# A change to a kernel

A Trainium2 kernel in raw Bass. Each change is traced through the code before it is run; then its result is given, and at the end why.

## The inputs

From the reference program:

~~~python
kernel_name = 'mk_sandwich_d1_jaxref_r4_b61a87'
_drawn_inputs = setup_inputs
def setup_inputs(seed: int=0):
    np.random.seed(seed)
    _w = jnp.asarray
    def _L0_attn_setup():
        import jax, jax.numpy as jnp
        import numpy as np
        N_IN = 256
        KSIZE = 31
        PAD_L = 30
        HEADS = 16
        key = jax.random.key(seed)
        k1, k2 = jax.random.split(key)
        B, T, C = (2, 512, N_IN)
        x = jax.random.normal(k1, (B, T, C), dtype=jnp.float32)
        w_lin = jax.random.normal(k2, (HEADS * KSIZE, C), dtype=jnp.float32) * (1.0 / np.sqrt(C))
        return {'x': x, 'w_lin': w_lin}
    _L0_attn_in = _L0_attn_setup()
    def _L0_ffn_setup():
        import jax, jax.numpy as jnp
        import numpy as np
        HIDDEN = 256
        MOE_FF = 128
        SHARED_FF = 704
        NUM_EXPERTS = 16
        TOP_K = 2
        NORM_TOPK = True
        key = jax.random.key(seed)
        ks = jax.random.split(key, 8)
        s = 0.02
        return {'layer_input': jax.random.normal(ks[0], (1, 512, HIDDEN), dtype=jnp.float32), 'gate_w': jax.random.normal(ks[1], (NUM_EXPERTS, HIDDEN), dtype=jnp.float32) * s, 'w_gate_up': jax.random.normal(ks[2], (NUM_EXPERTS, HIDDEN, 2 * MOE_FF), dtype=jnp.float32) * s, 'w_down': jax.random.normal(ks[3], (NUM_EXPERTS, MOE_FF, HIDDEN), dtype=jnp.float32) * s, 'shared_w_gate': jax.random.normal(ks[4], (SHARED_FF, HIDDEN), dtype=jnp.float32) * s, 'shared_w_up': jax.random.normal(ks[5], (SHARED_FF, HIDDEN), dtype=jnp.float32) * s, 'shared_w_down': jax.random.normal(ks[6], (HIDDEN, SHARED_FF), dtype=jnp.float32) * s, 'shared_gate_w': jax.random.normal(ks[7], (1, HIDDEN), dtype=jnp.float32) * s}
    _L0_ffn_in = _L0_ffn_setup()
    _d = {'L0_attn_x': _L0_attn_in['x'], 'L0_attn_w_lin': _L0_attn_in['w_lin'], 'L0_ffn_gate_w': _L0_ffn_in['gate_w'], 'L0_ffn_w_gate_up': _L0_ffn_in['w_gate_up'], 'L0_ffn_w_down': _L0_ffn_in['w_down'], 'L0_ffn_shared_w_gate': _L0_ffn_in['shared_w_gate'], 'L0_ffn_shared_w_up': _L0_ffn_in['shared_w_up'], 'L0_ffn_shared_w_down': _L0_ffn_in['shared_w_down'], 'L0_ffn_shared_gate_w': _L0_ffn_in['shared_gate_w']}
    _x0 = _d['L0_attn_x']
    _d['L0_attn_x'] = jax.random.normal(jax.random.fold_in(jax.random.key(seed), 1), (4, 2048, 256), dtype=_x0.dtype)
    del _x0
    return _d
def setup_inputs(seed=0):
    import zlib
    import numpy as np
    out = dict(_drawn_inputs(seed))
    spreads = {}
    factors = {}
    for name, (base, spread) in spreads.items():
        noise = np.random.default_rng([zlib.crc32(name.encode()), seed]).standard_normal(out[name].shape)
        drawn = base * np.exp(spread * noise) if base else spread * noise
        out[name] = jnp.asarray(drawn.astype(out[name].dtype))
    for name, factor in factors.items():
        out[name] = (out[name] * factor).astype(out[name].dtype)
    return out
~~~

## The kernel

This version passes the check below. Parts that the changes do not touch are left out, as marked.

~~~python
from contextlib import ExitStack
import concourse.bass as bass
from concourse import mybir
F32 = mybir.dt.float32
F32R = mybir.dt.float32r
BF16 = mybir.dt.bfloat16
U32 = mybir.dt.uint32
I32 = mybir.dt.int32
ALU = mybir.AluOpType
ACT = mybir.ActivationFunctionType
AX = mybir.AxisListType
P = 128
BATCH, SEQ, C = 4, 2048, 256
T = BATCH * SEQ
HEADS, KS, HC = 16, 31, 16
CC = C // P
J = 32
HALVES = 2
NB = T // J // HALVES
# ... lines 20 to 22 left out
MW = SLOT_C + HS
CB = 8
NCH = NB // CB
NT = T // P
FF, E, MF = 704, 16, 128
FT = 6
FL = FF - (FT - 1) * P
GW = 18
# ... lines 31 to 33 left out
NBK = NBLK + 1
EPS = 1e-5
def wait_apart(eng, passed, sem, value):
    eng.wait_ge(sem, value)
    eng.sem_inc(passed, 1)
def build_program(nc, x, xp, wd, gw, wsh, wdn, we, out):
# ... lines 40 to 46 left out
    with ExitStack() as ctx:
        def sb(name, shape, dt=F32):
            return ctx.enter_context(nc.sbuf_tensor(name, shape, dt))
# ... lines 50 to 53 left out
        logits = sb("logits", [P, NT, GW])
# ... lines 55 to 59 left out
        pb = [ctx.enter_context(nc.psum_tensor(f"bank{i}", [P, 512], F32)) for i in range(8)]
        top = TopTwo(nc, logits, sb, ctx.enter_context(nc.semaphore("top_step")))
        low = Area(ctx, nc, "low_parts", 4 * (CC * 2 * FF + FT * C))
        split = [sb("gh", [P, CC, 2 * FF], F32R), low.put("gl", [P, CC, 2 * FF], F32R, 0),
                 sb("dh", [P, FT, C], F32R), low.put("dl", [P, FT, C], F32R, 4 * CC * 2 * FF)]
        raw = low.put("graw", [P, CC, 2 * FF], F32, 0), low.put("draw", [P, FT, C], F32, 4 * CC * 2 * FF)
        attention(nc, x, xp, wd, gw, wsh, wdn, split, raw, xn_d, yn_d, ynt_d, x2_d, ident, ones, neg_half, eps, logits, top, pb)
# ... lines 67 to 73 left out
        with ExitStack() as inner:
# ... lines 75 to 78 left out
            route_and_share(nc, sems, we, split, parts, eh, el, xg, xg_in, turned, ynt_d, yn_d, logits, slots, share, shgate, ids,
                            block_expert, ident, ones, top, so, s_kept, sh_d, pb)
            experts(nc, eh, el, xg, xg_in, x_full, ids, first_d, yn_d, yg_d, ident, ones, block_expert, pb)
        shared_and_combine(nc, sems, split, turned, ynt_d, x2_d, yg_d, s_kept, sh_d, neg_half, eps, slots, share, shgate, out, pb)
class Area:
    def __init__(self, ctx, nc, name, size):
        self.nc, self.start = nc, -(-nc.sbuf_base // 32) * 32
        ctx.enter_context(nc.sbuf_tensor(name, [P, size // 4 + 8], F32))
    def put(self, name, shape, dt, at):
        return self.nc.alloc_sbuf_tensor_at(name, shape, dt, offset=self.start + at)
class TopTwo:
    EARLY = NT - 8
    def __init__(self, nc, logits, sb, s_step):
        self.nc, self.logits, self.s_step, self.steps = nc, logits, s_step, 0
# ... lines 93 to 96 left out
    def done(self, ve, ins):
        self.steps += 1
        ins.then_inc(self.s_step, 1)
# ... lines 100 to 103 left out
    def find(self, ve, lo, hi, pick, rest):
        v, n = self.nc.vector, hi - lo
        lg = self.logits[:, lo:hi, 0:E]
        rv = self.rev[:, None, :].to_broadcast([P, n, E])
        for k in range(TOPK):
            src = lg if k == 0 else rest[:]
            best, which = self.best[:, k, lo:hi], self.which[:, k, lo:hi]
            self.done(ve, v.tensor_reduce(best, src, AX.X, ALU.max))
            self.done(ve, v.tensor_tensor(pick[:], src, self.over_experts(best, n), ALU.is_equal))
            self.done(ve, v.tensor_tensor(pick[:], pick[:], rv, ALU.mult))
            self.done(ve, v.tensor_reduce(which, pick[:], AX.X, ALU.max))
            if k == 0:
                self.done(ve, v.tensor_tensor(pick[:], rv, self.over_experts(which, n), ALU.is_equal))
                self.done(ve, v.scalar_tensor_tensor(rest[:], pick[:], -3e38, lg, ALU.mult, ALU.add))
# ... lines 118 to 132 left out
def attention(nc, x, xp, wd, gw, wsh, wdn, split, raw, xn_d, yn_d, ynt_d, x2_d, ident, ones, neg_half, eps, logits, top, pb):
# ... lines 134 to 136 left out
    with ExitStack() as ctx:
        def sb(name, shape, dt=F32):
            return ctx.enter_context(nc.sbuf_tensor(name, shape, dt))
        def sem(name):
            return ctx.enter_context(nc.semaphore(name))
# ... lines 142 to 150 left out
        shift = sb("shift", [P, 2, 2])
# ... lines 152 to 160 left out
        rs = sb("rs", [P, 2, HEADS])
        av = sb("av", [P, 2, 2, C])
        st2 = sb("st2", [P, 2, 2, 6])
        mv2 = sb("mv2", [P, 2, 4, 2])
# ... lines 165 to 171 stand in the diff
        spare = ew[:].rearrange("p a b g k r -> p (a b g k r)")
        pick = spare[:, 0:top.EARLY * E].rearrange("p (t e) -> p t e", e=E)
        rest = spare[:, top.EARLY * E:2 * top.EARLY * E].rearrange("p (t e) -> p t e", e=E)
        gh, gl, dh, dl = split
        graw, draw = raw
        zero = sb("zero", [P, C])
        names = """ve_passed sp_passed w_in0 w_in1 w_hi w_lo zeros consts ident_ok places_ok gw_in padded
            x_in0 x_in1 st_ok mv_ok var_ok dev_ok norm_ok xn_ok xn_out0 xn_out1
# ... lines 180 to 192 stand in the diff
            for j in range(2):
                taps_step(0, NPR + j)
                product_step(0, j - 2)
            for i in range(NCH - 3):
                product_step(0, i)
            for i in range(NCH - 3, NCH + 7):
                product_step(0, i)
                taps_step(1, i - NCH - 1)
# ... lines 201 to 205 left out
            for i in range(NCH + 7):
                product_step(1, i)
        def at(h, i, f):
            if 0 <= i < 16:
                f(h * 16 + i)
        @block.sync
        def _(sp):
# ... lines 213 to 220 left out
            def load_xs(n):
# ... lines 222 to 225 left out
                if n % NCH == 0:
                    for k in range(2):
                        wait_apart(sp, s["sp_passed"], s[f"xn_out{k}"], (n // NCH + 1) * (NPR * 16))
                sp.wait_ge(s["pso_full"], n + 1)
                start = n // NCH * (2 * (NBB + 1)) + n % NCH * CB + n % NCH // (NCH // 2)
# ... lines 231 to 234 left out
            def load_xr(n):
                sp.wait_ge(s["x2_ok"], n * 2 + 2)
                sp.dma_start(xr[:, n % 2], x_nat[bass.ds(n * 2, 2)].rearrange("t p c -> p t c")).then_inc(s[f"xr_in{n % 2}"], 16)
            def store_x2(n):
                sp.wait_ge(s["x2_ok"], n * 2 + 6)
                sp.dma_start(x2_d[bass.ds(n * 2, 2)].rearrange("t p c -> p t c"), x2[:, n % 2]).then_inc(s[f"x2_out{n % 2}"], 16)
# ... lines 241 to 243 left out
            def store_ynt(n):
                sp.wait_ge(s["ynt_ok"], n * 2 + 2)
                sp.dma_start(ynt_d[bass.ds(n * 2, 2)].rearrange("n p c t -> p n c t"), ynt[:, n % 2]).then_inc(s[f"ynt_out{n % 2}"], 16)
            def taps_step(h, i):
                at(h, i + 4, load_x)
                at(h, i + 2, store_xn)
                if h == 0 and i == 0:
                    sp.dma_start(gws[:], gw).then_inc(s["gw_in"], 16)
                    sp.wait_ge(s["zeros"], 1)
                    for a in range(BATCH):
                        sp.dma_start(xn_d[a, 0], zero[0:J, 0:C]).then_inc(s["padded"], 16)
# ... lines 255 to 261 left out
            for q in range(2):
                for name in ("x2_out", "yn_out", "ynt_out"):
                    sp.wait_ge(s[f"{name}{q}"], HALVES * NCH * 8)
        @block.gpsimd
        def _(po):
# ... lines 267 to 275 stand in the diff
                if i == 0:
                    nc.gpsimd.memset(xbd[:, 0], 0.0).then_inc(s["places_ok"], 1)
                if i == 1:
                    nc.gpsimd.memset(xbd[:, 1], 0.0).then_inc(s["places_ok"], 1)
                if i == 2:
# ... lines 281 to 287 stand in the diff
                    part = slice(32 * k, 32 * k + 32)
                    po.wait_ge(s["norm_ok"], i + 4)
                    nc.gpsimd.memset(xbd[part, :, :, SLOT_C + k:SLOT_C + k + 1, :], 1.0).then_inc(s["places_ok"], 1)
                    nc.gpsimd.affine_select(out=mask[part, 0], in_=mask[part, 0], compare_op=ALU.is_ge, fill=0.0, base=-2,
                                            pattern=[[-1, J]], channel_multiplier=1).then_inc(s["places_ok"], 1)
                    nc.gpsimd.affine_select(out=mask[part, 1], in_=mask[part, 1], compare_op=ALU.is_ge, fill=0.0, base=0,
                                            pattern=[[1, J]], channel_multiplier=-1).then_inc(s["places_ok"], 1)
                    po.wait_ge(s["places_ok"], 5 + 4 * k)
                    nc.gpsimd.affine_select(out=mask[part, 1], in_=mask[part, 1], compare_op=ALU.is_ge, fill=0.0, base=J - 2,
                                            pattern=[[-1, J]], channel_multiplier=1).then_inc(s["places_ok"], 1)
# ... lines 298 to 308 stand in the diff
                scales(n, n % 2, mv, rstd, shift, "", 0, 2)
            def scales23(h, i):
                if i < NCH:
                    po.wait_ge(s["mv2_ok"], (h * NCH + i) * 2 + 2)
                if i >= 2:
                    po.wait_ge(s["mv3_ok"], (h * NCH + i - 2) * 2 + 2)
                scales(h * (NCH + 2) + i, i % 2, mv2, rstd2, shift2, 2, 0 if i < NCH else 2, 4 if i >= 2 else 2)
            def residual(n):
                q = n % 2
                po.wait_ge(s[f"xr_in{q}"], n // 2 * 16 + 16)
                if n > 1:
                    po.wait_ge(s[f"x2_out{q}"], n // 2 * 16)
                    po.wait_ge(s["yn_ok"], n * 2 + 2)
                for t in range(2):
                    po.wait_ge(s["z_ok"], n * 2 + t + 1)
                    nc.gpsimd.tensor_tensor(x2[:, q, t], av[:, q, t], xr[:, q, t], ALU.add).then_inc(s["x2_ok"], 1)
            def taps_step(h, i):
# ... lines 326 to 328 left out
                if h == 0 and 9 <= i < 13:
                    part = slice((i - 9) % 2 * FF, (i - 9) % 2 * FF + FF)
                    po.wait_ge(s["g_hi"], i - 8)
                    nc.gpsimd.tensor_tensor(gl[:, (i - 9) // 2, part], graw[:, (i - 9) // 2, part],
                                            gh[:, (i - 9) // 2, part].bitcast(F32), ALU.subtract)
                if h == 0 and 13 <= i < 16:
                    po.wait_ge(s["g_hi"], i - 8)
                    nc.gpsimd.tensor_tensor(dl[:, 2 * i - 26:2 * i - 24], draw[:, 2 * i - 26:2 * i - 24],
                                            dh[:, 2 * i - 26:2 * i - 24].bitcast(F32), ALU.subtract)
            def product_step(h, i):
                at(h, i - 2, residual)
                if 0 <= i - 1 < NCH + 2:
                    scales23(h, i - 1)
            po.sem_inc(s["x2_ok"], 4)
            flow(taps_step, product_step)
        @block.vector
        def _(ve):
            for name, credit in (("xtl_ok", 2), ("sub_ok", 4), ("av_ok", 4)):
                ve.sem_inc(s[name], credit)
            def spread(n):
# ... lines 349 to 354 left out
                for u in range(2):
# ... lines 356 to 358 left out
                    nc.vector.tensor_tensor(
# ... lines 360 to 362 left out
                        ALU.subtract).then_inc(s["sub_ok"], 1)
            def low(n):
                ve.wait_ge(s["xth_ok"], n * 2 + 2)
                for u in range(2):
                    nc.vector.tensor_tensor(xtl[:, n % 2, u], psx[u], xth[:, n % 2, u].bitcast(F32),
                                            ALU.subtract).then_inc(s["xtl_ok"], 1)
            def moments(n):
                q = n % 2
                ve.wait_ge(s[f"x_in{q}"], n // 2 * 16 + 16)
                for u in range(2):
                    nc.vector.bn_stats(st[:, q, u], xt[:, q, u]).then_inc(s["st_ok"], 1)
                for u in range(2):
                    wait_apart(ve, s["ve_passed"], s["st_ok"], n * 2 + u + 1)
                    nc.vector.bn_aggr(mv[:, q, u], st[:, q, u]).then_inc(s["mv_ok"], 1)
            def masked(n):
                h, i, q = n // NCH, n % NCH, n % 2
                if i == 0:
                    ve.wait_ge(s["probs_ok"], (h + 1) * J)
                if n == 0:
                    wait_apart(ve, s["ve_passed"], s["places_ok"], PLACES)
                ve.wait_ge(s["pso_full"], n + 1)
                for g in range(NG):
                    nc.vector.tensor_tensor(
                        am[:, q, g],
                        probs[:, bass.ds(i * CB, CB), g, None, :].to_broadcast([P, CB, 2, J]),
                        mask[:, None].to_broadcast([P, CB, 2, J]), ALU.mult).then_inc(s["am_ok"], 1)
            def divided(n):
                q = n % 2
                for t in range(2):
                    m = n * 2 + t
                    pv = pso[q][t][:, 0:NG * MW].rearrange("p (g w) -> p g w", g=NG)
                    ve.wait_ge(s["pso_full"], n + 3)
                    nc.vector.reciprocal(rs[:, t].rearrange("p (k g) -> p g k", g=NG),
                                         pv[:, :, SLOT_C:MW]).then_inc(s["rs_ok"], 1)
                    ve.wait_ge(s["rs_ok"], m + 1)
                    nc.vector.tensor_tensor(
                        av[:, q, t].rearrange("p (k g r) -> p g k r", k=HS, g=NG),
                        pv[:, :, 0:SLOT_C].rearrange("p g (k r) -> p g k r", k=HS),
                        rs[:, t].rearrange("p (k g) -> p g k", g=NG)[:, :, :, None].to_broadcast([P, NG, HS, HC]),
                        ALU.mult).then_inc(s["av_ok"], 1)
                for t in range(2):
                    m = n * 2 + t
                    ve.wait_ge(s["av_ok"], m + 5)
                    nc.vector.bn_stats(st2[:, q, t], av[:, q, t]).then_inc(s["st2_ok"], 1)
                for t in range(2):
# ... lines 408 to 421 stand in the diff
                at(h, i + 3, moments)
                if h == 0 and i == -2:
                    for c in range(CC):
                        ve.wait_ge(s["w_hi"], c + 1)
                        nc.vector.tensor_tensor(wl[:, c], wraw[:, c], wh[:, c].bitcast(F32), ALU.subtract).then_inc(s["w_lo"], 1)
# ... lines 427 to 433 stand in the diff
            top.find(ve, 0, top.EARLY, pick, rest)
        @block.scalar
        def _(act):
            for c in range(CC):
                act.dma_start(wraw[:, c], wd[:, c]).then_inc(s[f"w_in{c}"], 16)
            act.preload_act_table(ACT.Exp)
            for name, credit in (("xn_ok", 4), ("yn_ok", 4), ("lg_ok", 2)):
                act.sem_inc(s[name], credit)
            def weights_high(c):
                act.wait_ge(s[f"w_in{c}"], 16)
                nc.scalar.activation(wh[:, c], wraw[:, c], ACT.Copy).then_inc(s["w_hi"], 1)
            def normal(n):
# ... lines 446 to 449 left out
                for u in range(2):
                    nc.scalar.activation(xn[:, q, u], xt[:, q, u], ACT.Identity,
                                         scale=rstd[:, q, u:u + 1], bias=shift[:, q, u:u + 1]).then_inc(s["xn_ok"], 1)
            def high(n):
                for u in range(2):
# ... lines 455 to 457 left out
                    nc.scalar.activation(xth[:, n % 2, u], psx[u], ACT.Copy).then_inc(s["xth_ok"], 1)
# ... lines 459 to 462 left out
            def keep(n):
                if n == NPR:
                    act.wait_ge(s["am_ok"], NCH * NG)
                for u in range(2):
                    act.wait_ge(s["pse_full"], n * 2 + u + 5)
                    nc.scalar.activation(probs[:, :, :, bass.ds(n % NPR * 2 + u, 1)].rearrange("p b g j -> p g b j"),
                                         pse[u][:].rearrange("p (g b j) -> p g b j", g=NG, j=1),
                                         ACT.Copy).then_inc(s["probs_ok"], 1)
            def put_logits(n):
# ... lines 472 to 478 stand in the diff
                for t in range(2):
                    nc.scalar.activation(av[:, q, t], av[:, q, t], ACT.Identity, scale=rstd2[:, q, t:t + 1],
                                         bias=shift2[:, q, t:t + 1]).then_inc(s["z_ok"], 1)
            def normal2(n):
                q = n % 2
                act.wait_ge(s["norm2_ok"], n // NCH * (NCH + 2) + n % NCH + 3)
                if n > 1:
                    act.wait_ge(s[f"yn_out{q}"], n // 2 * 16)
                for t in range(2):
                    nc.scalar.activation(yn[:, q, t], x2[:, q, t], ACT.Identity, scale=rstd2[:, q, 2 + t:3 + t],
                                         bias=shift2[:, q, 2 + t:3 + t]).then_inc(s["yn_ok"], 1)
            def turned(n):
# ... lines 491 to 493 left out
                for t in range(2):
                    act.wait_ge(s["psy_full"], n * 2 + 2)
                    nc.scalar.activation(ynt[:, q, t], psy[t].rearrange("p (c t) -> p c t", c=CC), ACT.Copy
                                         ).then_inc(s["ynt_ok"], 1)
            def taps_step(h, i):
# ... lines 499 to 506 left out
                if h == 0 and 0 <= i < 4:
                    part = slice(i % 2 * FF, i % 2 * FF + FF)
                    act.dma_start(graw[:, i // 2, part], wsh[:, i // 2, part]).then_inc(s["g_in"], 16)
                if h == 0 and 4 <= i < 7:
                    act.dma_start(draw[:, 2 * i - 8:2 * i - 6], wdn[:, 2 * i - 8:2 * i - 6]).then_inc(s["g_in"], 16)
                if h == 0 and i == 8:
                    act.wait_ge(s["g_in"], 7 * 16)
                if h == 0 and 8 <= i < 12:
                    part = slice(i % 2 * FF, i % 2 * FF + FF)
                    nc.scalar.activation(gh[:, i // 2 - 4, part], graw[:, i // 2 - 4, part], ACT.Copy).then_inc(s["g_hi"], 1)
                if h == 0 and 12 <= i < 15:
# ... lines 518 to 524 stand in the diff
            flow(taps_step, product_step)
        @block.tensor
        def _(pe):
            for name, credit in (("psl_full", 4), ("pse_full", 4), ("pso_full", 2)):
                pe.sem_inc(s[name], credit)
            pe.wait_ge(s["ident_ok"], 1)
            def turn_x(n):
                if n == NPR:
                    pe.wait_ge(s["av_ok"], (NCH - 1) * 2 + 4)
                for u in range(2):
# ... lines 535 to 537 left out
                    for c in range(CC):
                        ins = nc.tensor.transpose(psx[u][:, c * P:(c + 1) * P], xn[:, n % 2, u, c * P:(c + 1) * P], ident[:])
                    ins.then_inc(s["psx_full"], 1)
            def taps(n):
                q = n % 2
                if n == NPR:
                    pe.wait_ge(s["av_ok"], NCH * 2 + 4)
                for u in range(2):
# ... lines 546 to 549 left out
                    for c in range(CC):
                        if n == 0:
                            pe.wait_ge(s["w_lo"], c + 1)
                        for a, w in ((xth, wh), (xth, wl), (xtl, wh)):
                            ins = nc.tensor.matmul(psl[q][u][:], a[:, q, u, c * P:(c + 1) * P],
# ... lines 555 to 557 left out
                    ins.then_inc(s["psl_full"], 1)
            def turn_e(n):
                for u in range(2):
                    pe.wait_ge(s["exp_ok"], n * 2 + u + 1)
                    for g in range(NG):
                        ins = nc.tensor.transpose(pse[u][:, g * P:(g + 1) * P],
                                                  ew[:, n % 2, u, g].rearrange("p k r -> p (k r)"), ident[:])
                    ins.then_inc(s["pse_full"], 1)
            def products(n, t):
# ... lines 567 to 569 left out
                for g in range(NG):
                    pe.wait_ge(s["am_ok"], n * NG + g + 1)
                    for side in range(2):
                        for b in range(CB // 2):
                            e = t * (CB // 2) + b
                            ins = nc.tensor.matmul(pso[q][t][J * b:J * b + J, g * MW:(g + 1) * MW],
                                                   am[:, q, g, e, side], xbd[:, q, e + side, :, g],
                                                   start=(g == 0 and side == 0), stop=(g == NG - 1 and side == 1),
                                                   skip_group_check=True)
                if t == 1:
                    ins.then_inc(s["pso_full"], 1)
            def turn_yn(n):
# ... lines 582 to 588 stand in the diff
            def router(n):
# ... lines 590 to 598 stand in the diff
                at(h, i - 2, turn_e)
# ... lines 600 to 608 stand in the diff
FIRST = 6
LATER = CHUNKS - FIRST
class Shared:
    SEMS = "yt_in0 yt_in1 yh_ok yl_ok gu_full sg_ok hf_ok hh_ok hl_ok dn_full".split()
    def __init__(self, ctx, nc, name, sems, split, turned, ynt_d, shgate, pb):
        def sb(n, shape, dt=F32):
            return ctx.enter_context(nc.sbuf_tensor(name + n, shape, dt))
        self.nc, self.ynt_d, self.shgate, self.pb = nc, ynt_d, shgate, pb
        self.gh, self.gl, self.dh, self.dl = split
# ... lines 618 to 630 left out
    def split_high(self, act, n):
        act.wait_ge(self.s[f"yt_in{n % 2}"], n // 2 * 16 + 16)
        self.nc.scalar.activation(self.yh[:, n % 2].rearrange("p c (t n) -> p t c n", t=4), self.yt[:, n % 2], ACT.Copy
                                  ).then_inc(self.s["yh_ok"], 1)
    def silu(self, act, n, m):
        f, k, g = self.size(m), m % 2, (m + FT * n) % 4
        act.wait_ge(self.s["gu_full"], n * FT + m + 1)
        self.nc.scalar.activation(self.sg[0:f, k], self.pb[2 * k][0:f, :], ACT.Silu).then_inc(self.s["sg_ok"], 1)
        act.wait_ge(self.s["hf_ok"], n * FT + m + 1)
        self.nc.scalar.activation(self.hh[0:f, g], self.hf[0:f, k], ACT.Copy).then_inc(self.s["hh_ok"], 1)
    def leave(self, act, n, to):
        act.wait_ge(self.s["dn_full"], n + 1)
        for t in range(4):
            o, done = to(t)
            bank, part = self.result(n, t)
            self.nc.scalar.activation(o, self.pb[bank][:, None, part], ACT.Copy,
                                      scale=self.shgate[:, n * 4 + t:n * 4 + t + 1]).then_inc(done, 1)
    def split_low(self, ve, n):
        ve.wait_ge(self.s["yh_ok"], n + 1)
        self.nc.vector.tensor_tensor(self.yl[:, n % 2].rearrange("p c (t n) -> p t c n", t=4), self.yt[:, n % 2],
                                     self.yh[:, n % 2].bitcast(F32).rearrange("p c (t n) -> p t c n", t=4),
                                     ALU.subtract).then_inc(self.s["yl_ok"], 1)
    def gated(self, ve, n, m):
        f, k = self.size(m), m % 2
        ve.wait_ge(self.s["sg_ok"], n * FT + m + 1)
        up = self.pb[2 * k + 1][:] if m < FT - 1 else self.pb[2 * k][FL:2 * FL, :]
        self.nc.vector.tensor_tensor(self.hf[0:f, k], self.sg[0:f, k], up, ALU.mult).then_inc(self.s["hf_ok"], 1)
    def inner_low(self, ve, n, m):
# ... lines 659 to 661 left out
        self.nc.vector.tensor_tensor(low, self.hf[0:f, k], self.hh[0:f, g].bitcast(F32), ALU.subtract
                                     ).then_inc(self.s["hl_ok"], 1)
    def gate_up(self, pe, n, m):
# ... lines 665 to 669 left out
        for half in range(2 if m < FT - 1 else 1):
            col = (2 * m + half) * P
            j = 0
            for c in range(CC):
                for w, y in ((self.gh, self.yh), (self.gh, self.yl), (self.gl, self.yh)):
                    ins = self.nc.tensor.matmul(self.pb[2 * k + half][:], w[:, c, col:col + P], y[:, n % 2, c, :],
                                                start=(j == 0), stop=(j == 5))
                    j += 1
        ins.then_inc(self.s["gu_full"], 1)
    def down(self, pe, n, m):
# ... lines 680 to 684 left out
        for t in range(4):
            bank, part = self.result(n, t)
            o = self.pb[bank][:, part]
            for j, (a, w) in enumerate(terms):
                ins = self.nc.tensor.matmul(o, a[:, g, t * P:(t + 1) * P], w[:, m, :],
                                            start=(m == 0 and t % 2 == 0 and j == 0), stop=(m == FT - 1 and j == 1),
                                            skip_group_check=True)
        if m == FT - 1:
            ins.then_inc(self.s["dn_full"], 1)
    def products(self, pe, lo, hi, between):
        self.gate_up(pe, lo, 0)
        self.gate_up(pe, lo, 1)
        for n in range(lo, hi):
            for m in range(FT):
                if m + 2 < FT:
                    self.gate_up(pe, n, m + 2)
                elif n + 1 < hi:
# ... lines 702 to 717 left out
def route_and_share(nc, sems, we, split, parts, eh, el, xg, xg_in, turned, ynt_d, yn_d, logits, slots, share, shgate, ids,
                    block_expert, ident, ones, top, so, s_kept, sh_d, pb):
# ... lines 720 to 722 left out
    with ExitStack() as ctx:
        def sb(name, shape, dt=F32):
            return ctx.enter_context(nc.sbuf_tensor(name, shape, dt))
# ... lines 726 to 747 left out
        def by_tile(name, at, dt=F32):
# ... lines 749 to 755 left out
        at = by_tile("at", half_h + 4096)
# ... lines 757 to 763 left out
        names = """so_ok e_in0 e_in1 e_hi e_lo iota_ok below_ok gap_ok exp_ok both_ok sums_ok cs_ok bcol_ok turn_ok
            listed_ok taken_ok ids_ok""".split()
        s = {n: ctx.enter_context(nc.semaphore("r_" + n)) for n in names}
        sh = Shared(ctx, nc, "s_", sems, split, turned, ynt_d, shgate, pb)
# ... lines 768 to 789 left out
        def _(po):
# ... lines 791 to 793 left out
            po.wait_ge(s["below_ok"], 1)
# ... lines 795 to 798 left out
            po.wait_ge(s["ids_ok"], 1)
# ... lines 800 to 802 left out
        def _(act):
            act.preload_act_table(ACT.Exp)
            nc.scalar.activation(ones_r[:], ones[:], ACT.Copy)
            act.wait_ge(s["below_ok"], 2)
            nc.scalar.activation(below_r[:], below[:], ACT.Copy).then_inc(s["below_ok"], 1)
# ... lines 808 to 810 left out
            nc.scalar.activation(zs[:], logits[:, :, E], ACT.Exp, scale=-1.0).then_inc(s["exp_ok"], 1)
# ... lines 812 to 816 left out
            for n in range(FIRST):
                for m in range(FT):
# ... lines 819 to 824 left out
                    if k in COPY_AT:
                        e = COPY_AT[k]
                        act.wait_ge(s[f"e_in{e % 2}"], e // 2 * 16 + 16)
                        nc.scalar.activation(eh[:, e:e + 1], eraw[:, e % 2:e % 2 + 1], ACT.Copy).then_inc(s["e_hi"], 1)
            leave(FIRST - 1)
        @block.vector
        def _(ve):
            v = nc.vector
            def done(ins):
                top.done(ve, ins)
            def choose():
                top.find(ve, top.EARLY, NT, pick, rest)
                v.tensor_tensor(gap[:], best[:, 1], best[:, 0], ALU.subtract).then_inc(s["gap_ok"], 1)
# ... lines 838 to 842 left out
            def weights():
                ve.wait_ge(s["exp_ok"], 2)
                done(v.tensor_scalar(den[:], gap[:], -1.0, -1.0, ALU.mult, ALU.add))
                done(v.reciprocal(share[:, :, 0], den[:]))
                done(v.tensor_tensor(share[:, :, 1], gap[:], share[:, :, 0], ALU.mult))
                done(v.tensor_scalar(zs[:], zs[:], -1.0, -1.0, ALU.mult, ALU.add))
                done(v.reciprocal(shgate[:], zs[:]))
            def counts():
# ... lines 851 to 853 left out
                done(v.tensor_copy(cs[:, :, 0:half], pb[6][:].rearrange("p (t e) -> p e t", e=E)))
                v.tensor_copy(cs[:, :, half:NT], pb[7][:].rearrange("p (t e) -> p e t", e=E)).then_inc(s["cs_ok"], 1)
                ve.wait_ge(s["cs_ok"], 1)
                done(v.tensor_tensor_scan(upto[:].rearrange("p e t -> p (e t)"), ones_l[:].rearrange("p e t -> p (e t)"),
                                          cs[:].rearrange("p e t -> p (e t)"), 0.0, ALU.mult, ALU.add))
            def bases():
                done(v.memset(edge[:, 0:1], 0.0))
                done(v.tensor_copy(edge[:, 1:E + 1], upto[:, :, NT - 1]))
                done(v.tensor_tensor(cnt[:], edge[:, 1:E + 1], edge[:, 0:E], ALU.subtract))
                done(v.tensor_scalar(nblk[:], cnt[:], 1.0 / P, (P - 1.0) / (2 * P), ALU.mult, ALU.add))
                done(v.tensor_scalar(nblk[:], nblk[:], 8388608.0, 8388608.0, ALU.add, ALU.subtract))
# ... lines 865 to 893 left out
            def listed(g):
                if g > 1:
                    ve.wait_ge(s["taken_ok"], g - 1)
                for j in range(g * GROUP, min(g * GROUP + GROUP, LISTS)):
# ... lines 898 to 900 left out
                    ins = v.tensor_scalar(in_blk[:, w, 1], col[:], blk_f[:, k, t:t + 1], own[:, 0:1], ALU.is_equal, ALU.mult)
                ins.then_inc(s["listed_ok"], 1)
            def expert_low(e):
# ... lines 904 to 906 left out
                v.tensor_tensor(el[:, e:e + 1], eraw[:, e % 2:e % 2 + 1], eh[:, e:e + 1].bitcast(F32),
                                ALU.subtract).then_inc(s["e_lo"], 1)
# ... lines 909 to 950 left out
        def _(pe):
            hb = both[:].rearrange("p t e -> p (t e)")
            def sums(of):
                for k in range(2):
                    nc.tensor.matmul(pb[6 + k][:], of[:], hb[:, 512 * k:512 * k + 512], start=True, stop=True).then_inc(s["sums_ok"], 1)
            def take(g):
                pe.wait_ge(s["listed_ok"], g + 1)
                for j in range(g * GROUP, min(g * GROUP + GROUP, LISTS)):
                    w = j % (2 * GROUP)
                    ins = nc.tensor.matmul(pb[6][:, 0:2 * NBK], in_row[:, w], in_blk[:, w].rearrange("p v w -> p (v w)"),
                                           start=(j == 0), stop=(j == LISTS - 1), skip_group_check=True)
                ins.then_inc(s["taken_ok"], 1)
            def between(n, m):
# ... lines 964 to 971 left out
                if k == 9:
                    pe.wait_ge(s["bcol_ok"], 1)
                    for c in range(NBT):
                        ins = nc.tensor.matmul(pb[7][0:1, c * P:(c + 1) * P], bcol[:, c:c + 1], ident[:], start=True, stop=True)
                    ins.then_inc(s["turn_ok"], 1)
# ... lines 977 to 981 left out
def experts(nc, eh, el, xg, xg_in, x_full, ids, first_d, yn_d, yg_d, ident, ones, block_expert, pb):
    with ExitStack() as ctx:
        def sb(name, shape, dt=F32):
            return ctx.enter_context(nc.sbuf_tensor(name, shape, dt))
        def sem(name):
            return ctx.enter_context(nc.semaphore(name))
        R = 8
# ... lines 989 to 1001 left out
        px, pg, ph, py = pb[0:2], pb[2:4], pb[4:6], pb[6:8]
# ... lines 1003 to 1035 left out
        def _(po):
            for b in range(R // 2, NBK):
                if b >= R:
                    po.wait_ge(s["x_full"], b + 1)
                gather_rows(nc, rows(b % R), yn_d, ids, b).then_inc(xg_in[b % R], 16)
        @block.tensor
        def _(pe):
            pe.sem_inc(s["x_full"], R)
            def turn_x(b, r):
                pe.wait_ge(xg_in[r], (b - r) * (16 // R) + 16)
                for c in range(CC):
                    ins = nc.tensor.transpose(px[r % 2][:, c * P:(c + 1) * P], rows(r)[:, c * P:(c + 1) * P], ident[:])
                ins.then_inc(s["x_full"], 1)
# ... lines 1049 to 1060 left out
            def gate_up(b, r):
# ... lines 1062 to 1064 left out
                for c in range(CC):
                    for a, w in ((xh, eh), (xh, el), (xl, eh)):
                        ins = nc.tensor.matmul(pg[r % 2][:, 0:2 * MF], a[:, r % 2, c * P:(c + 1) * P],
                                               w[:, bass.ds(e, 1), c * C:(c + 1) * C], start=(j == 0), stop=(j == 5))
                        j += 1
                ins.then_inc(s["gu_full"], 1)
# ... lines 1071 to 1073 left out
            def down(b, r):
# ... lines 1075 to 1077 left out
                for j, (a, w) in enumerate(((hh, eh), (hh, el), (hl, eh))):
                    ins = nc.tensor.matmul(py[r % 2][:, 0:C], a[:, r % 2], w[:, bass.ds(e, 1), 2 * C:3 * C],
                                           start=(j == 0), stop=(j == 2))
                ins.then_inc(s["y_full"], 1)
# ... lines 1082 to 1084 left out
        def _(act):
            act.preload_act_table(ACT.Silu)
            def x_high(b, r):
                act.wait_ge(s["x_full"], b + 1 + R)
                nc.scalar.activation(xh[:, r % 2], px[r % 2][:, 0:C], ACT.Copy).then_inc(s["xh_ok"], 1)
# ... lines 1090 to 1092 left out
            def h_high(b, r):
                act.wait_ge(s["ht_full"], b + 1)
                nc.scalar.activation(hh[:, r % 2], ph[r % 2][:, 0:P], ACT.Copy).then_inc(s["hh_ok"], 1)
            steps(act, lambda n, r: parts(n, r, (2, x_high), (-1, h_high), (1, silu)))
        @block.vector
        def _(ve):
            for name in ("xl_ok", "hm_ok", "hl_ok", "yo_ok"):
                ve.sem_inc(s[name], 2)
            def x_low(b, r):
                ve.wait_ge(s["xh_ok"], b + 1)
                nc.vector.tensor_tensor(xl[:, r % 2], px[r % 2][:, 0:C], xh[:, r % 2].bitcast(F32), ALU.subtract).then_inc(s["xl_ok"], 1)
            def gated(b, r):
                ve.wait_ge(s["sg_ok"], b + 1)
                nc.vector.tensor_tensor(hm[:, r % 2], sg[:, r % 2], pg[r % 2][:, MF:2 * MF], ALU.mult).then_inc(s["hm_ok"], 1)
# ... lines 1107 to 1114 left out
def shared_and_combine(nc, sems, split, turned, ynt_d, x2_d, yg_d, s_kept, sh_d, neg_half, eps, slots, share, shgate, out, pb):
    out_t = out.rearrange("a (n p) c -> (a n) p c", p=P)
    R, AHEAD = 8, 6
# ... lines 1118 to 1133 left out
    with ExitStack() as ctx:
        def sb(name, shape, dt=F32):
            return ctx.enter_context(nc.sbuf_tensor(name, shape, dt))
        y = sb("cy", [P, R, 2, TOPK, C])
        x2 = sb("cx2", [P, R, 2, C])
# ... lines 1139 to 1191 left out
        def _(act):
            act.preload_act_table(ACT.Silu)
            def centred(i):
                r = i % R
                for t in range(2):
                    act.wait_ge(s["mv_ok"], i * 2 + t + 1)
                    nc.scalar.activation(ff[:, r, t], ff[:, r, t], ACT.Identity, scale=-1.0,
                                         bias=mv[:, r, t, 0:1]).then_inc(s["z_ok"], 1)
# ... lines 1200 to 1299 left out
~~~

## The check

Each version is built for the chip and then run in the instruction-level simulator with its race detector on. The run must end, and the outputs must be finite and agree with the reference within bounds. A version can fail by a data race, a semaphore race, a deadlock, NaN or inf, wrong values, a read of memory that it has not written, or a refusal by the build. The simulator fills memory that was never written with NaN and refuses most reads of bytes that still belong to an earlier tile. The race detector takes semaphore waits and drains, with what follows from them, as order. Queue order serves between TensorE's matmuls and transposes, except in the row-tile case below; on another engine it does not order a compute instruction's write after an earlier compute instruction's read, whatever the distance. It also counts as data races, when nothing orders them, two engines on one PSUM bank and 32-partition quadrant, reads included; two matmuls from different row tiles of one tiling mode into one bank and quadrant; and two Pool instructions in which different Q7 cores both read or both write the same 16 partitions, the cores being counted from each operand's start partition. A wait on an engine's compute instruction covers its earlier compute instructions. Most reads of SBUF or PSUM bytes last written under another tensor's name are refused, padding included.

## Change 1, to the kernel above

~~~diff
--- before.py
+++ after.py
@@ -165,7 +165,8 @@
         rstd2 = sb("rstd2", [P, 2, 4])
         shift2 = sb("shift2", [P, 2, 4])
         x2 = sb("x2", [P, 2, 2, C])
-        st3 = sb("st3", [P, 2, 2, 6])
+        unused = sb("unused", [P, C])
+        by_count = sb("by_count", [P, 2])
         yn = sb("yn", [P, 2, 2, C])
         ynt = sb("ynt", [P, 2, 2, CC, P])
         gws = sb("gws", [P, CC, GW])
@@ -180,13 +181,20 @@
             psx_full xth_ok xtl_ok psl_full mx_ok sub_ok exp_ok pse_full probs_ok
             xs_in0 xs_in1 am_ok pso_full rs_ok av_ok st2_ok mv2_ok var2_ok dev2_ok norm2_ok
             z_ok xr_in0 xr_in1 x2_ok st3_ok mv3_ok yn_ok psy_full ynt_ok psg_full lg_ok
-            x2_out0 x2_out1 yn_out0 yn_out1 ynt_out0 ynt_out1 g_in g_hi""".split()
+            x2_out0 x2_out1 yn_out0 yn_out1 ynt_out0 ynt_out1 mean_ok shift_ok shift2_ok g_in g_hi""".split()
         s = {n: sem(n) for n in names}
         block = ctx.enter_context(nc.Block())
         psx, psl, pse = (pb[0][:, 0:C], pb[0][:, C:2 * C]), (pb[2:4], pb[4:6]), (pb[1], pb[6])
         pso, psy = (pb[0:2], pb[2:4]), (pb[7][:, 0:C], pb[7][:, C:2 * C])
         xn_rows = xn_d.rearrange("a b j c -> (a b) j c")
         PLACES = 2 + 4 * HS
+        ROUTED = 6
+        def apart(n):
+            return n >= NCH or n + ROUTED < NCH
+        def logits_place(n, t):
+            if apart(n):
+                return pb[4 + n % 2][:, t * C:t * C + GW]
+            return psy[t][:, 0:GW]
         def flow(taps_step, product_step):
             for i in range(-4, NPR):
                 taps_step(0, i)
@@ -267,9 +275,10 @@
             nc.gpsimd.memset(zero[:], 0.0).then_inc(s["zeros"], 1)
             nc.gpsimd.memset(neg_half[:], -0.5).then_inc(s["consts"], 1)
             nc.gpsimd.memset(eps[:], EPS).then_inc(s["consts"], 1)
+            nc.gpsimd.memset(by_count[:], 1.0 / C).then_inc(s["consts"], 1)
             nc.gpsimd.memset(ident[:], 0.0).then_inc(s["consts"], 1)
             po.wait_ge(s["zeros"], 1)
-            po.wait_ge(s["consts"], 3)
+            po.wait_ge(s["consts"], 4)
             nc.gpsimd.affine_select(out=ident[:], in_=ident[:], compare_op=ALU.not_equal, fill=1.0, base=0,
                                     pattern=[[-1, P]], channel_multiplier=1).then_inc(s["ident_ok"], 1)
             def places(i):
@@ -281,7 +290,7 @@
                     nc.gpsimd.memset(ones[:], 1.0).then_inc(s["consts"], 1)
                     nc.gpsimd.memset(mask[:], 1.0).then_inc(s["consts"], 1)
                     nc.gpsimd.iota(top.iota[:], pattern=[[-1, E]], base=E, channel_multiplier=0).then_inc(s["consts"], 1)
-                    po.wait_ge(s["consts"], 6)
+                    po.wait_ge(s["consts"], 8)
                     po.wait_ge(s["places_ok"], 2)
                 if 3 <= i < 3 + HS:
                     k = i - 3
@@ -298,11 +307,18 @@
                     po.wait_ge(s["places_ok"], 6 + 4 * k)
             def scales(n, q, mv_, rstd_, shift_, k, lo, hi):
                 w = hi - lo
+                if hi == 4:
+                    nc.gpsimd.tensor_tensor(mv_[:, q, 2:4, 1], mv_[:, q, 2:4, 1], by_count[:], ALU.mult).then_inc(s["mean_ok"], 1)
+                if lo == 0:
+                    nc.gpsimd.tensor_tensor(shift_[:, q, 0:2], zero[:, 0:2], mv_[:, q, 0:2, 0], ALU.subtract).then_inc(s[f"shift{k}_ok"], 1)
+                if hi == 4:
+                    po.wait_ge(s["mean_ok"], n // (NCH + 2) * NCH + n % (NCH + 2) - 1)
                 nc.gpsimd.tensor_tensor(rstd_[:, q, lo:hi], mv_[:, q, lo:hi, 1], eps[:, 0:w], ALU.add).then_inc(s[f"var{k}_ok"], 1)
-                nc.gpsimd.tensor_tensor(shift_[:, q, lo:hi], zero[:, 0:w], mv_[:, q, lo:hi, 0], ALU.subtract).then_inc(s[f"var{k}_ok"], 1)
-                po.wait_ge(s[f"var{k}_ok"], n * 2 + 2)
+                po.wait_ge(s[f"var{k}_ok"], n + 1)
                 nc.gpsimd.tensor_tensor(rstd_[:, q, lo:hi], rstd_[:, q, lo:hi], neg_half[:, 0:w], ALU.pow).then_inc(s[f"dev{k}_ok"], 1)
                 po.wait_ge(s[f"dev{k}_ok"], n + 1)
+                if lo == 0:
+                    po.wait_ge(s[f"shift{k}_ok"], n + 1 if k == "" else n // (NCH + 2) * NCH + n % (NCH + 2) + 1)
                 nc.gpsimd.tensor_tensor(shift_[:, q, lo:hi], shift_[:, q, lo:hi], rstd_[:, q, lo:hi], ALU.mult).then_inc(s[f"norm{k}_ok"], 1)
             def scales1(n):
                 po.wait_ge(s["mv_ok"], n * 2 + 2)
@@ -408,14 +424,6 @@
                     m = n * 2 + t
                     wait_apart(ve, s["ve_passed"], s["st2_ok"], m + 1)
                     nc.vector.bn_aggr(mv2[:, q, t], st2[:, q, t]).then_inc(s["mv2_ok"], 1)
-            def moments3(n):
-                ve.wait_ge(s["norm2_ok"], n // NCH * (NCH + 2) + n % NCH + 1)
-                for t in range(2):
-                    ve.wait_ge(s["x2_ok"], n * 2 + t + 5)
-                    nc.vector.bn_stats(st3[:, n % 2, t], x2[:, n % 2, t]).then_inc(s["st3_ok"], 1)
-                for t in range(2):
-                    wait_apart(ve, s["ve_passed"], s["st3_ok"], n * 2 + t + 1)
-                    nc.vector.bn_aggr(mv2[:, n % 2, 2 + t], st3[:, n % 2, t]).then_inc(s["mv3_ok"], 1)
             def taps_step(h, i):
                 at(h, i - 1, spread)
                 at(h, i + 1, low)
@@ -427,7 +435,6 @@
             def product_step(h, i):
                 at(h, i + 1, masked)
                 at(h, i - 1, divided)
-                at(h, i - 2, moments3)
             flow(taps_step, product_step)
             top.done(ve, nc.vector.tensor_copy(top.rev[:], top.iota[:]))
             ve.wait_ge(s["lg_ok"], top.EARLY + 2)
@@ -472,7 +479,17 @@
                 for t in range(2):
                     m = n * 2 + t
                     act.wait_ge(s["psg_full"], n * 2 + 2)
-                    nc.scalar.activation(logits[:, m:m + 1, :], psy[t][:, None, 0:GW], ACT.Copy).then_inc(s["lg_ok"], 1)
+                    nc.scalar.activation(logits[:, m:m + 1, :], logits_place(n, t)[:, None, :], ACT.Copy).then_inc(s["lg_ok"], 1)
+            def moments3(n):
+                q = n % 2
+                for t in range(2):
+                    act.wait_ge(s["x2_ok"], n * 2 + t + 5)
+                    nc.scalar.activation(unused[:], x2[:, q, t], ACT.Copy, scale=-1.0 / C,
+                                         accum_out=shift2[:, q, 2 + t:3 + t]).then_inc(s["st3_ok"], 1)
+                for t in range(2):
+                    act.wait_ge(s["st3_ok"], n * 2 + t + 1)
+                    nc.scalar.activation(unused[:], x2[:, q, t], ACT.Square, bias=shift2[:, q, 2 + t:3 + t],
+                                         accum_out=mv2[:, q, 2 + t, 1:2]).then_inc(s["mv3_ok"], 1)
             def centred(n):
                 q = n % 2
                 act.wait_ge(s["norm2_ok"], n // NCH * (NCH + 2) + n % NCH + 1)
@@ -518,7 +535,8 @@
                     nc.scalar.activation(dh[:, 2 * i - 24:2 * i - 22], draw[:, 2 * i - 24:2 * i - 22], ACT.Copy
                                          ).then_inc(s["g_hi"], 1)
             def product_step(h, i):
-                at(h, i - 6, put_logits)
+                at(h, i - ROUTED, put_logits)
+                at(h, i - 3, moments3)
                 at(h, i - 2, centred)
                 at(h, i - 4, normal2)
                 at(h, i - 5, turned)
@@ -582,7 +600,10 @@
                 for t in range(2):
                     m = n * 2 + t
                     pe.wait_ge(s["yn_ok"], m + 5)
-                    pe.wait_ge(s["lg_ok"], n * 2 + 2)
+                    if n > 0:
+                        pe.wait_ge(s["ynt_ok"], n * 2)
+                    if n == 0 or not apart(n - 1):
+                        pe.wait_ge(s["lg_ok"], n * 2 + 2)
                     for c in range(CC):
                         ins = nc.tensor.transpose(psy[t][:, c * P:(c + 1) * P], yn[:, n % 2, t, c * P:(c + 1) * P], ident[:])
                     ins.then_inc(s["psy_full"], 1)
@@ -590,9 +611,11 @@
                 if n == 0:
                     pe.wait_ge(s["gw_in"], 16)
                 pe.wait_ge(s["ynt_ok"], n * 2 + 2)
+                if n > 1:
+                    pe.wait_ge(s["lg_ok"], n * 2)
                 for t in range(2):
                     for c in range(CC):
-                        ins = nc.tensor.matmul(psy[t][:, 0:GW], ynt[:, n % 2, t, c], gws[:, c, :],
+                        ins = nc.tensor.matmul(logits_place(n, t), ynt[:, n % 2, t, c], gws[:, c, :],
                                                start=(c == 0), stop=(c == CC - 1))
                     ins.then_inc(s["psg_full"], 1)
             def taps_step(h, i):
@@ -600,9 +623,9 @@
                 at(h, i + 1, turn_x)
                 at(h, i, taps)
             def product_step(h, i):
-                at(h, i - 6, router)
+                at(h, i - ROUTED, router)
+                at(h, i - 5, turn_yn)
                 at(h, i, lambda n: products(n, 0))
-                at(h, i - 5, turn_yn)
                 at(h, i, lambda n: products(n, 1))
             flow(taps_step, product_step)
 CHUNKS = T // 512
~~~

### Trace

**1. The hunks in order.**
- SBUF: `st3` goes; `unused` [P,256] (1024 B per partition) and `by_count` [P,2] come.
- Names: `mean_ok`, `shift_ok` and `shift2_ok` are added. `ROUTED = 6`, `apart` and `logits_place` are added (banks 4 and 5, or `psy` in bank 7).
- Pool start: a `by_count` memset increments `consts`; the first wait goes from 3 to 4.
- Pool `places`, i == 2: the wait on `consts` goes from 6 to 8.
- Pool `scales`: `mean_ok` multiply, earlier shift subtract, `var` counted once per call, new shift wait.
- DVE: `moments3` and its call are removed.
- ACT: `put_logits` reads `logits_place`; a new `moments3` uses `accum_out` into `shift2` and `mv2`.
- PE: `turn_yn` and `router` waits change; `turn_yn` now precedes both `products` calls.

**2. Sizes.** NB = 8192/32/2 = 128 and NCH = 128/8 = 16. `at` gives n = 16h + i.

**3. Banks 4 and 5 for the logits.** Do they meet the taps' `psl[1] = pb[4:6]`?
- `apart` holds for n ≤ 9 and n ≥ 16. In half 0, router(9) runs in step 15, and taps(17), which writes banks 4 and 5, runs in step 18.
- Before it, router(11) in step 17 waits `lg_ok >= 22`. Less the credit of 2 that is 20 increments, so put_logits 0..9 have finished.
- Reuse of a bank by router(n) waits `lg_ok >= 2n`, which covers put_logits(n-2).
- On entry, the products of each half need `am_ok`, and `masked` at i = 0 waits `probs_ok >= (h+1)*J`. So the taps of that half were already consumed. Banks 4 and 5 are free.

**4. Bank 7.** turn_yn(10) has no `lg_ok` wait, because logits 9 are in bank 5. `ynt_ok >= 20` means turned(9) has read `psy`. turn_yn(11) waits `lg_ok >= 24`, which is logits 0..10. turn_yn(16) waits 34, which is logits 0..15. This closes, and the first matmul of t = 1 clears only bits of the bank, not t = 0's finished data.

**5. Counts in `scales`.**
- `mean_ok`: n = 18h + i gives 16h + i - 1. The first call, i = 2, asks for 1; i = 17 asks for 16; half 1 with i = 2 asks for 17. One increment per call with hi == 4 supplies exactly these.
- `shift2_ok`: i = 0 asks for 1, i = 15 for 16, and half 1 with i = 0 for 17. `var` asks for n + 1 with one increment per call. All are reachable.

**6. New ACT `moments3`.** The first pass accumulates -mean into `shift2[:, q, 2+t]`; the second accumulates the squares of x - mean. Pool multiplies them by 1/256, so the values are right. Could the first pass overwrite a shift that normal2(n-2) still reads? `x2_ok >= 2n+t+5` means residual(n) ran. For n > 1 that waited `yn_ok >= 2n+2`, and less the credit of 4 this covers normal2(n-2). Bias and accumulator operands in SBUF are legal for ScalarE. The two accumulations of one pass write `unused` without a wait between them that covers the first. That is write after write on a strict FIFO engine; the Trainium skill does not say whether such a pair counts as ordered.

**7. Waits lost with the DVE `moments3`.** These were `norm2_ok`, `x2_ok` and `st3_ok`. In step i the `x2_ok` wait showed that residual(i-2) had read `av[i%2]`. In step i+1, divided(i) writes the same `av[q]`, and its `bn_aggr` writes `mv2[q,t]`, which scales23(i-2) read.
- What orders them now? The printed `divided` waits only `pso_full`, `rs_ok`, `av_ok` and `st2_ok`.
- Behind `pso_full`, PE in step n carries turn_yn(n-5): `yn_ok` of n-5 and `ynt_ok` of n-6. ACT's step n-1 adds moments3(n-4) and centred(n-3). None reaches residual(n-2) or scales23(n-2).
- The opening lines of `products` and SP's `product_step` are left out; they feed `xs_in`, so this cannot be fully settled. It looks like a data race for n = 2, if the run gets there.

**8. `consts`, counted by hand.** Pool's opening lines are all in the diff.
- `neg_half` gives 1, `eps` 2, `by_count` 3, `ident` 4. `consts >= 4` is met. The `affine_select` on `ident` increments `ident_ok`, not `consts`.
- In `places(2)`: `ones` gives 5, `mask` 6, `top.iota` 7. Next comes `po.wait_ge(s["consts"], 8)`.
- Does an eighth increment exist? In the old code the same list without `by_count` gives 3, then 6, and the waits were exactly 3 and 6. No other printed line increments `consts`, and the branch runs once. Seven increments meet a wait of eight.

**9. What stops.** Pool halts in `places(2)`. The per-slot memsets and `affine_select`s of `places(3..)` never run, so `places_ok` stays at 2. DVE's `masked(0)` waits for PLACES = 18, since HS = 4 gives 2 + 16. Pool also runs no later `scales1`, so `norm_ok` stops, and with it ACT's normalised tiles, PE's transposes and taps, and the probabilities. SP's closing waits on `x2_out` and the others cannot be met. No engine can free another.

**10. Does anything come before it?** The suspected race of step 7 needs products, which need `am_ok` from `masked`; that code is never reached. `moments3`, the logits banks and `mean_ok` also lie in product steps behind the stop. The part of `scales` that runs earlier, for `scales1`, has k = "" and closes: `shift_ok` asks for n + 1 with one increment per call.

**11. Weighing.** The wait for 8 against 7 increments is certain on every schedule and is met in the first tap steps. The lost order on `av` and `mv2` lies behind it. The forecast is a hang on Pool's `consts` wait. The remaining doubt is an increment of `consts` in an omitted line, which the old exact count of 6 speaks against.

Verdict before the run: it deadlocks (chance of passing: 3 in 100).

### Result

The version deadlocked.

~~~text
DeadlockException: Deadlock detected!
simulate(): machine quiescent with 9 timeline(s) still parked — deadlock:
  The program has branches, so an instruction said to be still to come may never run.
  Core 0: PL is stuck at I-726 (EventSemaphore, just before kernel.py:313): consts (Sem108) is 7 and must be >= 8. Everything found on this core that adds to it has run; PL I-723 (Iota, kernel.py:292) is the last in program order.
  Core 0: PE is stuck at I-4589 (EventSemaphore, just before kernel.py:557): xn_ok (Sem120) is 16 and must be >= 17. ACT I-3148 (Activation, kernel.py:458) would add 1, but comes 1 instruction after I-3147, where ACT is stuck; 51 more instructions would add to it.
  Core 0: SP is stuck at I-99 (DMACopy, kernel.py:223): xn_ok (Sem120) is 16 and must be >= 18. ACT I-3148 (Activation, kernel.py:458) would add 1, but comes 1 instruction after I-3147, where ACT is stuck; 51 more instructions would add to it.
  Core 0: ACT is stuck at I-3147 (EventSemaphore, just before kernel.py:458): norm_ok (Sem119) is 6 and must be >= 7. PL I-733 (TensorTensor, kernel.py:322) would add 1, but comes 5 instructions after I-726, where PL is stuck; 25 more instructions would add to it.
  Core 0: DVE is stuck at I-1718 (TensorTensor, kernel.py:383): xth_ok (Sem124) is 12 and must be >= 14. ACT I-3157 (Activation, kernel.py:465) would add 1, but comes 7 instructio
~~~

## Trying a fix

Step 8 of the trace found this fault. The message puts PL at I-726, with `consts` at 7 where 8 is required and the Iota, I-723, as its last increment. The repair must ask for the seven increments that exist, so the wait becomes 7.

~~~diff
--- before.py
+++ after.py
@@ -291,5 +291,5 @@
                     nc.gpsimd.memset(mask[:], 1.0).then_inc(s["consts"], 1)
                     nc.gpsimd.iota(top.iota[:], pattern=[[-1, E]], base=E, channel_multiplier=0).then_inc(s["consts"], 1)
-                    po.wait_ge(s["consts"], 8)
+                    po.wait_ge(s["consts"], 7)
                     po.wait_ge(s["places_ok"], 2)
                 if 3 <= i < 3 + HS:
~~~

A wait for 7 still covers every constant, including `by_count`, and Pool can reach the later places. The other new counts close. The risk is the hidden second fault of step 7: without the DVE `moments3`, no printed wait orders `divided(n)` after `residual(n-2)` read `av`, or its `bn_aggr` after Pool read `mv2`. Left-out SP and PE lines may supply that order through `load_xr` and `load_xs`. The chance is a little under even. Chance of passing: 42 in 100.

The patched version failed with a data race.

~~~text
RaceCondition: Single-core race (core 0)
WRITE(unused) without proper synchronization with prior op WRITE(unused) which is Activation instruction #149, but this WRITE is only synchronized with Activation instructions through #148.
Prior Instruction I-3361 : ACT Activation wait:S[x2_ok]>=5 out=[dt.float32@unused_set:[[256, 128], [1, 256]], dt.float32@shift2_set+2:[[8, 128], [1, 1]]] in=[dt.float32@x2_set:[[1024, 128], [1, 256]], 0, -0.00390625, 0] func=ActivationFunctionType.Copy  update:S[st3_ok]++1
Current Instruction I-3363 : ACT Activation wait:S[x2_ok]>=6 out=[dt.float32@unused_set:[[256, 128], [1, 256]], dt.float32@shift2_set+3:[[8, 128], [1, 1]]] in=[dt.float32@x2_set+256:[[1024, 128], [1, 256]], 0, -0.00390625, 0] func=ActivationFunctionType.Copy  update:S[st3_ok]++1
~~~

### A second try, on top of the first

The run shows that the first fault is gone and that another it hid now shows. I-3363, the t = 1 Copy of ACT's `moments3(0)`, writes `unused` while ordered only through Activation #148; #149, the t = 0 Copy, wrote the same tile. The change's single `unused` brings this about. The slip recurs: the first Square waits for `st3_ok` at 2n+1, which does not cover the second Copy; nothing orders the two Squares, nor the next tile's first Copy. Each write needs its predecessor's completion; waits supply it without more SBUF. The same missing order on reused tiles stands in `divided`: without DVE's old `x2_ok` wait, no printed line orders `av` and `mv2` after Pool's reads. Left-out lines may, but `x2_ok` at 2n+2, less credit 4, covers `residual(n-2)` and the earlier `scales23`.

~~~diff
--- before.py
+++ after.py
@@ -405,4 +405,6 @@
             def divided(n):
                 q = n % 2
+                if n > 1:
+                    ve.wait_ge(s["x2_ok"], n * 2 + 2)
                 for t in range(2):
                     m = n * 2 + t
@@ -483,10 +485,16 @@
             def moments3(n):
                 q = n % 2
-                for t in range(2):
+                if n > 0:
+                    act.wait_ge(s["mv3_ok"], n * 2)
+                for t in range(2):
+                    if t == 1:
+                        act.wait_ge(s["st3_ok"], n * 2 + 1)
                     act.wait_ge(s["x2_ok"], n * 2 + t + 5)
                     nc.scalar.activation(unused[:], x2[:, q, t], ACT.Copy, scale=-1.0 / C,
                                          accum_out=shift2[:, q, 2 + t:3 + t]).then_inc(s["st3_ok"], 1)
                 for t in range(2):
-                    act.wait_ge(s["st3_ok"], n * 2 + t + 1)
+                    act.wait_ge(s["st3_ok"], n * 2 + 2)
+                    if t == 1:
+                        act.wait_ge(s["mv3_ok"], n * 2 + 1)
                     nc.scalar.activation(unused[:], x2[:, q, t], ACT.Square, bias=shift2[:, q, 2 + t:3 + t],
                                          accum_out=mv2[:, q, 2 + t, 1:2]).then_inc(s["mv3_ok"], 1)
~~~

The four passes over `unused` now form a chain within and across tiles, and every count is supplied by an earlier ACT instruction, so those waits cannot deadlock. The wait in `divided(n)` asks for `residual(n-2)`, one product step earlier on Pool, which needs only older DVE work. No SBUF is added. What remains is risk in left-out lines, or another hidden race on the logits banks; the traced counts there close. Chance of passing: 77 in 100.

The patched version passed the check.

The run confirms that both faults are gone; the patched version was not run on a chip. The four passes over `unused` are ordered by a chain of waits; a slot per pass would need fewer waits, for more SBUF. No printed line reads `unused`, so that chain is shown only to satisfy the check. The second try was wrong that nothing ordered the next tile's first Copy: it waits on `x2_ok` for the first half of `residual(n+1)`, which waited on `z_ok` for `centred(n+1)`, and ACT issues that after the Squares of `moments3(n)`. So the added wait for `mv3_ok` at `n * 2` is redundant, while the waits within a tile supply order that was missing. The `x2_ok` wait in `divided` was not tested alone. It rests on left-out lines and may add order that they already supply. The moved moments and logits banks stay.

## Why change 1 failed

Two rules decide the case. The first is arithmetic from the code: a wait must not exceed the increments that can reach it. Before the change, the waits for 3 and 6 matched the memsets and the iota exactly.

The second is the check's: only semaphore waits, drains and what follows from them count as order on ScalarE, so queue order did not order one write of `unused` after another. Before the change DVE's `bn_stats` wrote a separate part of `st3` for each `n % 2` and `t`, so neighbouring passes shared no output.

A chip would be harmed by the first fault too: the Trainium skill's page on debugging hangs lists an unsatisfiable semaphore wait as a usual cause of a hang. For `unused` no such harm is shown: no printed line reads it.

The trace in hindsight. The verdict before the run was right, and step 8 decided it. Step 9 took HS = 4 from a line left out; the hang does not need it, and the first message shows DVE parked on `xth_ok`, not yet at the `places_ok` wait that the step named.

Step 6 left open whether two writes of `unused` count as ordered. The first try's run settles it for the check: they do not. That try's forecast named only the risk on `av` and `mv2` and missed this one.

Step 7's lost order on `av` and `mv2` was never reported, and part of it rested on left-out lines. The patched version supplies it with `ve.wait_ge(s["x2_ok"], n * 2 + 2)`. The residual(n-2) that this covers comes after the scales that read `mv2` on Pool. Whether the wait was strictly needed is not shown.

To carry over. When a change adds an increment to a counted semaphore, list every increment in program order and recompute each later wait threshold. Here one new memset moved 3 to 4 and should have moved 6 to 7. When it adds a scratch output that several instructions share, see that each write is ordered after the one before it, even if nothing reads the scratch, or give the writes separate places. For this check the order must come, outside TensorE, from a wait, a drain or what follows from them, and an order that already follows through another engine needs no new wait.
